# A change to a kernel

A Trainium2 kernel in raw Bass. Each change is traced through the code before it is run; then its result is given, and at the end why.

## The inputs

From the reference program:

~~~python
kernel_name = 'mk_gnn_preln_d4_gnn_r32_dc3f7c'
~~~

The reference program's inputs, by name, type and shape:

~~~text
x: float32 [50000, 96]
src: int32 [50000]
dst: int32 [50000]
edge_attr_32: float32 [50000, 32]
edge_attr_96: float32 [50000, 96]
edge_weight: float32 [50000]
L0_gnn_Wq: float32 [96, 96]
L0_gnn_bq: float32 [96]
L0_gnn_Wk: float32 [96, 96]
L0_gnn_bk: float32 [96]
L0_gnn_We: float32 [96, 96]
L0_gnn_be: float32 [96]
L0_gnn_Wv: float32 [96, 96]
L0_gnn_bv: float32 [96]
L1_gnn_mW1: float32 [128, 96]
L1_gnn_mb1: float32 [96]
L1_gnn_mW2: float32 [96, 96]
L1_gnn_mb2: float32 [96]
L1_gnn_gW1: float32 [128, 96]
L1_gnn_gb1: float32 [96]
L1_gnn_gW2: float32 [96, 1]
L1_gnn_gb2: float32 [1]
L1_gnn_uW1: float32 [192, 96]
L1_gnn_ub1: float32 [96]
L1_gnn_uW2: float32 [96, 96]
L1_gnn_ub2: float32 [96]
L1_gnn_ln_g: float32 [96]
L1_gnn_ln_b: float32 [96]
L3_gnn_W: float32 [96, 96]
L3_gnn_b: float32 [96]
~~~

## The kernel

This version passes the check below. Parts that the changes do not touch are left out, as marked.

~~~python
from contextlib import ExitStack
import concourse.bass as bass
from concourse import mybir
P = 128
N = 50000
D = 96
HEADS = 8
HD = D // HEADS
ED = 32
CH = -(-N // (P * 8)) * 8
J = 8
NB = CH // J
# ... lines 13 to 21 left out
CHS = CH + J
SLOTS = P * CHS
YW = 2 * D + 5
NX = NB + 1
# ... lines 26 to 41 left out
class Own:
    def __init__(self, eng, sem, per_step=0):
        self.eng, self.sem, self.per_step = eng, sem, per_step
        self.first, self.base, self.n = 0, 0, 0
    def loop(self):
        self.first, self.n = self.n, 0
    def step(self, index):
        self.base, self.n = index * self.per_step + self.first, 0
    def add(self, ins):
        ins.then_inc(self.sem, 1)
        self.n += 1
    def settle(self):
        self.eng.wait_ge(self.sem, self.base + self.n)
    def do(self, ins):
        self.add(ins)
        self.settle()
    def end(self):
        assert self.n == self.per_step, (self.n, self.per_step)
# ... lines 60 to 69 left out
def after(eng, sem, count):
    if isinstance(count, int) and count < 1:
        return
    eng.wait_ge(sem, count)
# ... lines 74 to 108 left out
def program(nc, x, src, dst, edge_attr_32, edge_attr_96, edge_weight,
            Wq, bq, Wk, bk, We, be, Wv, bv,
            mW1, mb1, mW2, mb2, gW1, gb1, gW2, gb2, uW1, ub1, uW2, ub2, ln_g, ln_b, W3, b3, out):
    V, A, T, G = nc.vector, nc.scalar, nc.tensor, nc.gpsimd
# ... lines 113 to 135 left out
    with outer:
# ... lines 137 to 140 left out
        s_stream = [Stream([nc.alloc_semaphore(name=f"gathered{k}_{h}") for h in range(K)]) for k in range(3)]
        s_single = nc.alloc_semaphore(name="gathered_single")
        of_pass = []
        def sem(name):
# ... lines 145 to 155 left out
        def sems(name):
            return [sem(f"{name}_{h}") for h in range(2)]
        def quad(name):
            return [sem(f"{name}_{h}") for h in range(K)]
        def cols(t, b):
            return t[:, bass.ds(b * J, J)]
# ... lines 162 to 200 left out
        s_w = sem("weights_loaded")
# ... lines 202 to 231 left out
        iroot = sb("iroot", [P, CHS], F32, nodes)
# ... lines 233 to 235 left out
        def ln_stats(dve, own, b, xin, st, mv, s_mv):
# ... lines 237 to 244 left out
            last.then_inc(s_mv, 1)
        def ln_root(act, b, mv, rn, s_mv, s_sd):
            after(act, s_mv, b + 1)
            A.activation(rn[:, 2, :], mv[:, :, 1], ACT.Sqrt, bias=eps[:]).then_inc(s_sd, 1)
        def ln_scale(dve, own, b, mv, rn, s_sd, s_rn):
            after(dve, s_sd, b + 1)
            own.do(V.reciprocal(rn[:, 0, :], rn[:, 2, :]))
            V.scalar_tensor_tensor(out=rn[:, 1, :], in0=mv[:, :, 0], scalar=-1.0, in1=rn[:, 0, :],
                                   op0=ALU.mult, op1=ALU.mult).then_inc(s_rn, 1)
        def ln_norm(act, b, xin, to, rn, s_rn, func):
            after(act, s_rn, b + 1)
            for j in range(J):
                last = A.activation(to[:, j, :], xin[:, j, :], func, scale=rn[:, 0, j:j + 1], bias=rn[:, 1, j:j + 1])
            return last
        def gather_rows(act, n, h, index, b, s_ix, s_free):
            s_free.wait(act, h, 16 * J * n)
            A.copy(idx_s[:, h, :], cols(index, b)).then_inc(s_ix, 1)
# ... lines 262 to 267 left out
        def scan_step(dve, own, h, w, g, S, slots=2, s_s=None, done=None):
# ... lines 269 to 281 left out
        with ExitStack() as ph:
# ... lines 283 to 311 left out
            s_pad, s_in, s_tail = sem("padding_set"), sem("edges_loaded"), sem("tails_written")
            s_iota, s_zero, s_v, s_diag, s_pf = (sem("iotas"), sem("zeros_set"), sem("graph_vector"),
                                                 sem("diag_ready"), sem("first_broadcast"))
            s_b, s_pc, s_bc = sem("b_and_ends"), sem("carry_summed"), sem("rows_broadcast")
            s_r, s_q = sem("degrees_ready"), sem("degree_roots")
# ... lines 317 to 445 left out
        with ExitStack() as p0:
# ... lines 447 to 451 left out
            mv = sb("n0_mv", [P, K, 2 * J, 2], F32, p0)
            rn = sb("n0_rn", [P, K, 3, 2 * J], F32, p0)
# ... lines 454 to 456 left out
            s_x, s_g, s_st, s_sh, s_sx = (quad("n0_x_in"), s_stream[0], quad("n0_stored"), quad("n0_h_stored"),
                                          quad("n0_own_stored"))
            s_ix, s_mv, s_sd, s_rn, s_h, s_tp, s_tc, s_kf, s_kd, s_one = map(sem, (
                "n0_rows_set", "n0_stats", "n0_root", "n0_scale", "n0_h_ready", "n0_tp_full", "n0_tp_copied",
                "n0_kv_full", "n0_kv_copied", "n0_ones"))
            s_own1, s_own2, s_kz, s_wf, s_wc = map(sem, (
                "n0_vector_stats", "n0_vector_scale", "n0_pointers_zeroed", "n0_weights_full", "n0_weights_copied"))
            with nc.Block() as block:
                @block.sync
                def _(sp):
# ... lines 467 to 478 left out
                    def store_turned(b, n, h):
                        after(sp, s_tc, 2 * b + 2)
                        sp.sem_inc(s_turn_s)
                        sp.dma_start(turned_of(hT_t, b), hT[0:D, h].rearrange("d g e -> d (g e)")
                                     ).then_inc(s_st[h], 16)
                    def store_kv(b, n, h):
                        after(sp, s_kd, 4 * b + 4)
                        sp.sem_inc(s_turn_s)
                        sp.dma_start(rows_of(kv_t, 0, b), kv[:, h]).then_inc(s_st[h], 16)
                    skewed(sp, (1, store_own), (3, store_turned), (2, store_h), (4, store_kv), (-2, load))
                    for h in range(K):
                        sp.wait_ge(s_sx[h], 16 * OF[h])
                        sp.wait_ge(s_sh[h], 32 * OF[h])
                        sp.wait_ge(s_st[h], 32 * OF[h])
# ... lines 493 to 526 left out
                def _(act):
# ... lines 528 to 543 left out
                    def turned(b, n, h):
                        after(act, s_kf, 4 * b - 12)
                        act.wait_ge(s_st[h], 32 * n)
# ... lines 547 to 552 left out
                def _(dve):
# ... lines 554 to 556 left out
                    def stats(b, n, h):
# ... lines 558 to 569 left out
                        last.then_inc(s_mv, 1)
# ... lines 571 to 574 left out
                    def copy(b, n, h):
                        dve.wait_ge(s_st[h], 32 * n)
# ... lines 577 to 581 left out
        with ExitStack() as p0:
# ... lines 583 to 591 left out
            yx = sb("d1_yx", [P, K, J, 2 * D], F32, p0)
            st = sb("d1_st", [P, 2, J, 6], F32, p0)
            mv = sb("d1_mv", [P, K, J, 2], F32, p0)
            rn = sb("d1_rn", [P, K, 3, J], F32, p0)
            mv2 = sb("d1_mv2", [P, K, J, 2], F32, p0)
            rn2 = sb("d1_rn2", [P, K, 3, J], F32, p0)
# ... lines 598 to 602 left out
            s_ea, s_ht, s_h0, s_x, s_se, s_st, s_sc = (
                quad("d1_ea_in"), quad("d1_turned_in"), quad("d1_h0_in"), quad("d1_x_in"),
                quad("d1_e_stored"), quad("d1_stored"), s_stream[0])
            s_te, s_tc, s_eo, s_ee, s_pu, s_ut, s_po, s_hs = map(sems, (
                "d1_te_full", "d1_te_copied", "d1_eo_full", "d1_e_ready", "d1_pu_full", "d1_gelu",
                "d1_po_full", "d1_h_ready"))
            s_sl, s_one, s_mv, s_sd, s_rn, s_ln, s_x2, s_mv2, s_sd2, s_rn2, s_y0 = map(sem, (
                "d1_slots", "d1_ones", "d1_stats", "d1_root", "d1_scale", "d1_ln_ready", "d1_x2_ready", "d1_stats2",
                "d1_root2", "d1_scale2", "d1_y0_ready"))
            s_own1, s_own2, s_own3, s_own4, s_own5 = map(sem, (
                "d1_vector_stats", "d1_vector_scale", "d1_vector_x2", "d1_vector_stats2", "d1_vector_scale2"))
            with nc.Block() as block:
                @block.sync
                def _(sp):
# ... lines 617 to 639 left out
                    def store(b, n, h):
                        after(sp, s_y0, b + 1)
                        sp.sem_inc(s_turn_s)
                        sp.dma_start(rows_of(x2n_t, 0, b), yx[:, h, :, D:2 * D]).then_inc(s_st[h], 16)
                        for t in y_t:
                            sp.dma_start(rows_of(t, 0, b), yx[:, h, :, 0:D]).then_inc(s_st[h], 16)
                    skewed(sp, (6, store_e), (2, load_x), (-2, load), (7, store), (0, load_h0), (-2, load_turned))
                    for h in range(K):
                        sp.wait_ge(s_se[h], 16 * OF[h])
                        sp.wait_ge(s_st[h], 48 * OF[h])
# ... lines 650 to 705 left out
                def _(act):
                    def slots(b, n, h):
                        s_sc.wait(act, h, 16 * J * n)
                        A.copy(idx_s[:, h, :], cols(seg_i, b)).then_inc(s_sl, 1)
                        A.copy(seg_s[:, h], cols(seg, b)).then_inc(s_sl, 1)
# ... lines 711 to 716 left out
                    def gelu(g):
                        def run(b, n, h):
                            after(act, s_po[g], b - 1)
                            after(act, s_pu[g], b + 1)
                            A.activation(uT[0:D, h % 2, g, :], pu[g][0:D, :], ACT.Gelu, bias=c_u1[:]
                                         ).then_inc(s_ut[g], 1)
                        return run
                    def norm(b, n, h):
                        after(act, s_x2, b - 3)
                        ln_norm(act, b, hs[:, h], ln[:, h], rn[:, h], s_rn, ACT.Identity).then_inc(s_ln, 1)
                    def norm2(b, n, h):
                        act.wait_ge(s_st[h], 48 * n)
                        ln_norm(act, b, yx[:, h, :, D:2 * D], yx[:, h, :, 0:D], rn2[:, h], s_rn2, ACT.Relu
                                ).then_inc(s_y0, 1)
# ... lines 731 to 735 left out
                def _(dve):
# ... lines 737 to 744 left out
                    def add(g):
                        def run(b, n, h):
                            c = slice(4 * g, 4 * g + 4)
                            after(dve, s_ln, b - 3)
                            dve.wait_ge(s_h0[h], 16 * (n + 1))
                            after(dve, s_po[g], b + 1)
                            V.tensor_tensor(hs[:, h, c, :], h0[:, h, c, :], po[g][:], ALU.add).then_inc(s_hs[g], 1)
                        return run
                    def stats(b, n, h):
                        after(dve, s_hs[0], b + 1)
                        after(dve, s_hs[1], b + 1)
                        after(dve, s_rn, b - 3)
                        after(dve, s_mv, b)
                        ln_stats(dve, own1, b, hs[:, h], st[:, 0], mv[:, h], s_mv)
                    def scale(b, n, h):
                        after(dve, s_ln, b - 3)
                        own2.step(b)
                        ln_scale(dve, own2, b, mv[:, h], rn[:, h], s_sd, s_rn)
                    def update(b, n, h):
                        own3.step(b)
                        after(dve, s_ln, b + 1)
                        own3.do(V.tensor_tensor(ln[:, h], ln[:, h], r_all[:, 0:1, :].to_broadcast([P, J, D]), ALU.mult))
                        own3.do(V.tensor_tensor(ln[:, h], ln[:, h], r_all[:, 1:2, :].to_broadcast([P, J, D]), ALU.add))
                        own3.end()
                        dve.wait_ge(s_x[h], 48 * (n + 1))
                        dve.wait_ge(s_st[h], 48 * n)
                        V.tensor_tensor(yx[:, h, :, D:2 * D], xs[:, h], ln[:, h], ALU.add).then_inc(s_x2, 1)
                    def stats2(b, n, h):
                        after(dve, s_x2, b + 1)
                        after(dve, s_rn2, b - 3)
                        after(dve, s_mv2, b)
                        ln_stats(dve, own4, b, yx[:, h, :, D:2 * D], st[:, 1], mv2[:, h], s_mv2)
                    def scale2(b, n, h):
                        after(dve, s_y0, b - 3)
                        own5.step(b)
                        ln_scale(dve, own5, b, mv2[:, h], rn2[:, h], s_sd2, s_rn2)
                    skewed(dve, (3, scale), (3, evict(1)), (2, add(0)), (4, scale2), (2, stats), (3, update),
                           (0, evict(0)), (1, add(1)), (3, stats2))
        s_sc.close(OF)
        retire()
        with ExitStack() as p1:
# ... lines 786 to 804 left out
            mv = sb("e0_mv", [P, K, J, 2], F32, p1)
            rn = sb("e0_rn", [P, K, 3, J], F32, p1)
# ... lines 807 to 814 left out
            s_td, s_dc, s_qf, s_qk, s_tp, s_tc, s_uf, s_uc, s_sb, s_su = map(sems, (
                "e0_td_full", "e0_td_copied", "e0_q_full", "e0_q_by_k", "e0_tp_full", "e0_tp_copied", "e0_u_full",
                "e0_u_ready", "e0_xb_stored", "e0_u_stored"))
            s_ix, s_ms, s_pe, s_ke, s_rs, s_sc, s_ex, s_rd, s_s, s_rz, s_ho, s_x1, s_xb, s_mv, s_sd, s_rn, s_h = map(sem, (
# ... lines 819 to 821 left out
            s_own1, s_own2, s_own3, s_own4, s_v, s_cr, s_x0, s_one = map(sem, (
# ... lines 823 to 826 left out
            with nc.Block() as block:
                @block.sync
                def _(sp):
# ... lines 830 to 861 left out
                    skewed(sp, (9, store_u), (5, store_xb), (6, store_h), (4, edges_only(store_sums)),
                           (-1, edges_only(load_e)), (0, edges_only(load_x)), (-1, edges_only(load_hd)), total=NX)
                    for h in range(2):
                        sp.wait_ge(s_sb[h], 16 * (NX // 2))
                        sp.wait_ge(s_su[h], 16 * (NX // 2))
# ... lines 867 to 884 left out
                def _(pe):
# ... lines 886 to 925 left out
                    skewed(pe, (5, turn(0)), (0, edges_only(turn_dst(0))), (6, start_update(1)),
                           (1, edges_only(query(0))), (4, turn(1)), (-1, edges_only(turn_dst(1))),
                           (0, edges_only(query(1))), (5, start_update(0)), (3, edges_only(carry)), total=NX)
                @block.scalar
                def _(act):
                    def slots(b, n, h):
                        gather_rows(act, n, h, src_i, b, s_ix, s_g)
                    def masks(b, n, h):
                        after(act, s_s, b - 3)
                        A.copy(scan_s[:, h], cols(scan, b)).then_inc(s_ms, 1)
                    def keep(b, n, h):
                        s_g.wait(act, h, 16 * J * (n + 1))
                        A.copy(cols(ptr_e, b).unsqueeze(2), gk[:, h, :, 0:1]).then_inc(s_pe, 1)
# ... lines 939 to 951 left out
                    def norm(b, n, h):
# ... lines 953 to 955 left out
                        ln_norm(act, b, x1[:, h], hh[:, h], rn[:, h], s_rn, ACT.Relu).then_inc(s_h, 1)
# ... lines 957 to 968 left out
                    skewed(act, (-2, edges_only(masks)), (4, turned(1)), (1, edges_only(exps)), (6, start_keep(1)),
                           (-4, edges_only(slots)), (0, edges_only(keep)), (3, norm), (4, turned(0)),
                           (-1, edges_only(dst_turned(0))), (-1, edges_only(dst_turned(1))), (5, start_keep(0)),
                           (2, lambda b, n, h: ln_root(act, b, mv[:, h], rn[:, h], s_mv, s_sd)), total=NX)
                @block.vector
                def _(dve):
                    own1, own2, own3, own4, first = (
                        Own(dve, s_own1, J - 1), Own(dve, s_own2, 1), Own(dve, s_own3, 1),
                        Own(dve, s_own4, 1), Own(dve, s_v))
# ... lines 978 to 981 left out
                    def per_head(w):
                        return w.unsqueeze(3).to_broadcast([P, J, HEADS, HD])
# ... lines 984 to 1024 left out
                    def reciprocals(b, n, h):
                        own4.step(b)
                        own4.do(V.tensor_scalar(rz[:], S[:, h, :, D:WZ], 1e-6, None, ALU.add))
                        V.reciprocal(rz[:], rz[:]).then_inc(s_rz, 1)
# ... lines 1029 to 1034 left out
                    def add(b, n, h):
                        dve.wait_ge(s_x[h], 16 * (n + 1))
                        after(dve, s_h, b - 3)
                        after(dve, s_xb, b - 3)
                        V.tensor_tensor(x1[:, h], ho[:], xs[:, h], ALU.add).then_inc(s_x1, 1)
                    def first_sums(b, n, h):
# ... lines 1041 to 1050 left out
                        first.do(V.reciprocal(Z[:, D:WZ], Z[:, D:WZ]))
                        v = Z[:, 0:D].rearrange("p (a d) -> p a d", d=HD)
                        first.do(V.tensor_tensor(v, v, Z[:, D:WZ].unsqueeze(2).to_broadcast([P, HEADS, HD]), ALU.mult))
# ... lines 1054 to 1059 left out
                    def stats(b, n, h):
                        after(dve, s_x1, b + 1)
                        after(dve, s_rn, b - 3)
                        after(dve, s_mv, b)
                        ln_stats(dve, own2, b, x1[:, h], st, mv[:, h], s_mv)
                    def bias(b, n, h):
                        after(dve, s_sb[h % 2], 16 * pairs_before(n, h))
                        V.tensor_tensor(xb[:, h % 2], x1[:, h], r_all[:, 1:2, :].to_broadcast([P, J, D]), ALU.add
                                        ).then_inc(s_xb, 1)
                    def scale(b, n, h):
                        after(dve, s_h, b - 3)
                        own3.step(b)
                        ln_scale(dve, own3, b, mv[:, h], rn[:, h], s_sd, s_rn)
                    skewed(dve, (2, edges_only(messages)), (2, edges_only(sums)), (2, edges_only(reciprocals)),
                           (1, edges_only(keys)), (2, edges_only(normalise)), (1, edges_only(by_query(1))),
                           (1, edges_only(by_query(0))), (3, scale), (1, edges_only(scores)), (1, edges_only(clip)),
                           (2, update), (2, stats), (2, bias), total=NX)
        s_g.close(OF)
        retire()
        with ExitStack() as p3:
# ... lines 1080 to 1093 left out
            yx = sb("e1_yx", [P, K, J, 2 * D], F32, p3)
            st = sb("e1_st", [P, 2, J, 6], F32, p3)
            mv = sb("e1_mv", [P, K, J, 2], F32, p3)
            rn = sb("e1_rn", [P, K, 3, J], F32, p3)
            mv2 = sb("e1_mv2", [P, K, J, 2], F32, p3)
            rn2 = sb("e1_rn2", [P, K, 3, J], F32, p3)
            tp = ps("e1_tp", [P, 4 * P], p3)
            pm = ps("e1_pm", [P, 4 * P], p3)
            pg = ps("e1_pg", [P, 4 * P], p3)
            po = [ps(f"e1_po{g}", [P, 4, D + 1], p3) for g in range(2)]
            pu = ps("e1_pu", [P, 4 * P], p3)
            pv = [ps(f"e1_pv{g}", [P, 4, D], p3) for g in range(2)]
            s_e, s_g, s_ss, s_u, s_h1, s_xb, s_st = (
                quad("e1_ea_in"), s_stream[0], quad("e1_sums_stored"), quad("e1_u0_in"), quad("e1_h1_in"),
                quad("e1_xb_in"), quad("e1_stored"))
            s_po, s_th, s_pd, s_pv, s_hs = map(sems, (
                "e1_po_full", "e1_gate_tanh", "e1_gated", "e1_pv_full", "e1_h_ready"))
# ... lines 1111 to 1120 stand in the diff
            with nc.Block() as block:
                @block.sync
                def _(sp):
                    def load(b, n, h):
                        after(sp, s_tp, 2 * b - 6)
                        load_padded(sp, xe[:, h, :, 0:ED], edge_attr_32, e32_tail, b, s_e[h])
                    def load_u(b, n, h):
                        after(sp, s_pr, b - 1)
                        sp.sem_inc(s_turn_s)
                        sp.dma_start(u0[:, h % 2], slots_of(u0_t, 0, b)).then_inc(s_u[h], 16)
                    def load_h1(b, n, h):
                        after(sp, s_hs[0], b - 1)
                        after(sp, s_hs[1], b - 1)
                        sp.sem_inc(s_turn_s)
                        sp.dma_start(h1[:, h % 2], slots_of(h1_t, ROWS, b)).then_inc(s_h1[h], 16)
                    def load_xb(b, n, h):
                        after(sp, s_x2, b - 1)
# ... lines 1138 to 1143 left out
                    def store(b, n, h):
                        after(sp, s_y0, b + 1)
                        sp.sem_inc(s_turn_s)
                        sp.dma_start(slots_of(x2s_t, 0, b), yx[:, h, :, D:2 * D]).then_inc(s_st[h], 16)
                        sp.dma_start(slots_of(y_t[1], ROWS, b), yx[:, h, :, 0:D]).then_inc(s_st[h], 16)
                    skewed(sp, (6, load_u), (16, store), (0, edges_only(load)), (9, load_h1), (11, load_xb),
                           (7, edges_only(store_sums)), total=NX)
                    for h in range(K):
                        sp.wait_ge(s_st[h], 32 * OFX[h])
# ... lines 1153 to 1168 left out
                def _(pe):
# ... lines 1170 to 1202 left out
                    def turn_gelu(g):
                        def run(b, n, h):
                            after(pe, s_gr, b + 1)
                            after(pe, s_ut, 2 * b + g)
                            for j in range(4):
                                last = T.transpose(pu[0:D, j * P:(j + 1) * P], ur[:, h % 2, 4 * g + j, :], ident[:])
                            last.then_inc(s_ta, 1)
                        return run
                    def outer_layer(g):
                        def run(b, n, h):
                            after(pe, s_ut, 2 * b + 1 + g)
# ... lines 1214 to 1223 left out
                    skewed(pe, (3, hidden_m(0)), (7, turn_gelu(0)), (3, hidden_g(0)), (3, hidden_m(1)),
                           (3, hidden_g(1)), (4, edges_only(message(1))), (2, edges_only(turn(0))),
                           (4, edges_only(message(0))), (2, edges_only(turn(1))), (8, outer_layer(1)),
                           (7, turn_gelu(1)), (8, outer_layer(0)), (6, edges_only(carry)), total=NX)
                @block.scalar
                def _(act):
                    def slots(b, n, h):
                        gather_rows(act, n, h, row_e, b, s_ix, s_g)
                    def masks(b, n, h):
                        after(act, s_s, b - 3)
                        A.copy(scan_s[:, h], cols(scan, b)).then_inc(s_ms, 1)
# ... lines 1235 to 1257 left out
                            A.activation(gate[:, h, 4 * g:4 * g + 4, :], po[g][:, :, D:D + 1], ACT.Tanh,
                                         scale=0.5).then_inc(s_th[g], 1)
                        return edges_only(run)
                    def gelu(b, n, h):
                        after(act, s_pr, b + 1)
                        A.activation(ur[:, h % 2], ur[:, h % 2], ACT.Gelu).then_inc(s_gr, 1)
                    def gelu_turned(g):
                        def run(b, n, h):
                            after(act, s_pv[g], b - 1)
                            after(act, s_ta, 2 * b + 1 + g)
                            A.copy(uT[0:D, h % 2, g, :], pu[0:D, :]).then_inc(s_ut, 1)
                        return run
# ... lines 1270 to 1290 stand in the diff
                            c = slice(4 * g, 4 * g + 4)
                            after(dve, s_s, b - 1)
                            after(dve, s_th[g], b + 1)
                            V.scalar_tensor_tensor(out=g_[:, h % 2, c, :], in0=gate[:, h, c, :].to_broadcast([P, 4, D]),
                                                   scalar=1.0, in1=po[g][:, :, 0:D], op0=ALU.add, op1=ALU.mult
                                                   ).then_inc(s_pd[g], 1)
                        return edges_only(run)
                    def sums(b, n, h):
                        after(dve, s_pd[0], b + 1)
                        after(dve, s_pd[1], b + 1)
                        own.step(b)
                        after(dve, s_ms, b + 1)
                        dve.wait_ge(s_ss[h], 16 * n)
                        after(dve, s_pr, b - 3)
# ... lines 1305 to 1313 left out
                    def first_sums(b, n, h):
# ... lines 1315 to 1317 left out
                        after(dve, s_pr, b - 3)
                        V.tensor_tensor(S[:, h, 0, :], Z[:, 0:D], pm[:, 0:D], ALU.add).then_inc(s_s, 1)
                    def total(b, n, h):
                        (first_sums if isinstance(b, int) and b == NB else sums)(b, n, h)
                    def hidden(b, n, h):
                        after(dve, s_s, b + 1)
                        dve.wait_ge(s_u[h], 16 * (n + 1))
                        after(dve, s_ta, 2 * b - 2)
                        V.tensor_tensor(ur[:, h % 2], S[:, h], u0[:, h % 2], ALU.add).then_inc(s_pr, 1)
                    def add(g):
                        def run(b, n, h):
                            c = slice(4 * g, 4 * g + 4)
                            after(dve, s_ln, b - 1)
                            dve.wait_ge(s_h1[h], 16 * (n + 1))
                            after(dve, s_pv[g], b + 1)
                            V.tensor_tensor(hs[:, h % 2, c, :], h1[:, h % 2, c, :], pv[g][:], ALU.add
                                            ).then_inc(s_hs[g], 1)
                        return run
                    def stats(b, n, h):
                        after(dve, s_hs[0], b + 1)
                        after(dve, s_hs[1], b + 1)
                        after(dve, s_rn, b - 3)
                        after(dve, s_mv, b)
                        ln_stats(dve, own2, b, hs[:, h % 2], st[:, 0], mv[:, h], s_mv)
                    def scale(b, n, h):
                        after(dve, s_ln, b - 3)
                        own3.step(b)
                        ln_scale(dve, own3, b, mv[:, h], rn[:, h], s_sd, s_rn)
                    def update(b, n, h):
                        own4.step(b)
                        after(dve, s_ln, b + 1)
                        v = ln[:, h % 2]
                        own4.do(V.tensor_tensor(v, v, r_all[:, 0:1, :].to_broadcast([P, J, D]), ALU.mult))
                        own4.end()
                        dve.wait_ge(s_xb[h], 16 * (n + 1))
                        dve.wait_ge(s_st[h], 32 * n)
# ... lines 1354 to 1372 stand in the diff
                    first.do(V.tensor_scalar(z0[:], zx[:, 0:D], ALPHA, None, ALU.mult))
        s_g.close(OF)
        retire()
        def wide(t, b, k):
            return cols(t, b)[:, :, k:k + 1].to_broadcast([P, J, D])
        def first_slots(table, first):
            return table[first:first + SLOTS, :].rearrange("(p j) d -> p j d", p=P)[:, CH, :]
        def finish_round(dve, own, s_cr, count, before, s_z, pc):
            own.do(V.tensor_tensor(Z[:, 0:D], F[:, 0:D], before, ALU.add))
            own.add(V.memset(F[:], 0.0))
            dve.wait_ge(s_cr, count)
            own.do(V.tensor_tensor(Z[:, 0:D], Z[:, 0:D], pc[:], ALU.add))
            V.scalar_tensor_tensor(out=zs[:], in0=Z[:, 0:D], scalar=zx[:, 2 * D:2 * D + 1], in1=z0[:], op0=ALU.mult,
                                   op1=ALU.add).then_inc(s_z, 1)
        with ExitStack() as p5:
# ... lines 1388 to 1402 left out
            mv = sb("d3_mv", [P, K, J, 2], F32, p5)
            rn = sb("d3_rn", [P, K, 3, J], F32, p5)
# ... lines 1405 to 1408 left out
            s_g, s_yo, s_cx, s_st, s_xn, s_sz, s_so = (
                s_stream[0], quad("r0_own_in"), quad("r0_start_stored"), quad("r0_stored"), quad("d3_in"),
                quad("d3_z_stored"), quad("d3_out_stored"))
            s_ix, s_ms, s_ck, s_cy, s_cu, s_ss, s_up, s_y, s_own, s_v, s_cr, s_zv, s_zo = map(sem, (
                "r0_rows_set", "r0_masks_set", "r0_start_term", "r0_start_sum", "r0_start_added", "r0_sums", "r0_summed", "r0_values", "r0_vector",
                "r0_vector_first", "r0_carry", "r0_first_values", "r0_first_stored"))
            s_x3, s_xo, s_mv, s_sd, s_rn, s_h, s_tp, s_tc, s_pz, s_z, s_o, s_own1, s_own2 = map(sem, (
                "d3_x3", "d3_x3_biased", "d3_stats", "d3_root", "d3_scale", "d3_h_ready", "d3_tp_full", "d3_tp_copied", "d3_po_full",
                "d3_z_ready", "d3_out_ready", "d3_vector_stats", "d3_vector_scale"))
            s_t = sem("d3_tail_stored")
            out_v = out[0:FULL * CH, :].rearrange("(p j) d -> p j d", j=CH)
            with nc.Block() as block:
                @block.sync
                def _(sp):
# ... lines 1423 to 1435 left out
                    def store_y(b, n, h):
                        after(sp, s_y, b + 1)
                        sp.sem_inc(s_turn_s)
                        sp.dma_start(slots_of(y_t[0], ROWS, b), ys[:, h]).then_inc(s_st[h], 16)
# ... lines 1440 to 1451 left out
                    sp.dma_start(y_t[0][ROWS:ROWS + SLOTS, :].rearrange("(p j) d -> p j d", p=P)[:, CH + 1:CHS, :],
                                 zeros[:, 0:D].unsqueeze(1).to_broadcast([P, J - 1, D])).then_inc(s_zo, 16)
# ... lines 1454 to 1457 left out
                    for h in range(K):
                        sp.wait_ge(s_cx[h], 16 * OF[h])
                        sp.wait_ge(s_st[h], 16 * OF[h])
# ... lines 1461 to 1480 left out
                    def add(b, n, h):
                        after(pe, s_ss, b + 1)
                        for g in range(2):
                            last = T.matmul(pu[h % 2][g][:], ident[:], S[:, h % 2, 4 * g:4 * g + 4, :], start=False, stop=True)
                        last.then_inc(s_up, 1)
# ... lines 1486 to 1504 left out
                def _(act):
                    def slots(b, n, h):
                        gather_rows(act, n, h, row_e, b, s_ix, s_g)
                        after(act, s_ss, b - 3)
                        A.copy(scan_s[:, h], cols(scan, b)).then_inc(s_ms, 1)
                    def begin(b, n, h):
# ... lines 1511 to 1513 left out
                        for j in range(J):
                            last = A.activation(cs[:, h, j, :], yo[:, h, j, :], ACT.Copy, scale=cols(kc_e, b)[:, j, 1:2])
                        last.then_inc(s_ck, 1)
                    def value(b, n, h):
                        act.wait_ge(s_st[h], 16 * n)
                        after(act, s_up, b + 1)
                        for j in range(J):
                            last = A.activation(ys[:, h, j, :], pu[h % 2][j // 4][:, j % 4, :], ACT.Copy,
                                                scale=cols(kc_e, b)[:, j, 0:1])
                        last.then_inc(s_y, 1)
                    def norm(b, n, h):
                        after(act, s_tp, 2 * b - 2)
                        ln_norm(act, b, x3[:, h], h3[:, h % 2], rn[:, h], s_rn, ACT.Relu).then_inc(s_h, 1)
# ... lines 1527 to 1537 left out
                    skewed(act, (-2, slots), (0, copy), (2, value),
                           (-4, lambda b, n, h: ln_root(act, b, mv[:, h], rn[:, h], s_mv, s_sd)),
                           (0, begin), (-3, norm), (-2, turned))
                @block.vector
                def _(dve):
                    own, first = Own(dve, s_own, 2 * J - 1), Own(dve, s_v)
                    own1, own2 = Own(dve, s_own1, 1), Own(dve, s_own2, 1)
# ... lines 1545 to 1553 left out
                    def add(b, n, h):
                        dve.wait_ge(s_xn[h], 32 * (n + 1))
                        after(dve, s_h, b - 3)
                        after(dve, s_xo, b - 3)
                        V.tensor_tensor(x3[:, h], xn[:, h], yn[:, h], ALU.add).then_inc(s_x3, 1)
                        after(dve, s_x3, b + 1)
                        after(dve, s_rn, b - 3)
                        ln_stats(dve, own1, b, x3[:, h], st, mv[:, h], s_mv)
                    def scale(b, n, h):
                        after(dve, s_h, b - 3)
                        own2.step(b)
                        ln_scale(dve, own2, b, mv[:, h], rn[:, h], s_sd, s_rn)
                    def bias(b, n, h):
                        after(dve, s_o, b - 3)
                        V.tensor_tensor(xo[:, h], x3[:, h], r_all[:, 2:3, :].to_broadcast([P, J, D]), ALU.add
# ... lines 1569 to 1583 left out
        with ExitStack() as p6:
# ... lines 1585 to 1591 left out
            s_v, s_ix, s_g, s_up, s_s, s_st, s_ss = (sem("r_vector"), sem("r_rows_set"), s_stream[2],
                                                     sem("r_summed"), sem("r_values"), sem("r_stored"), sem("r_sums"))
            s_c, s_h = sems("r_start_loaded"), quad("r_values_loaded")
            s_end = [sem(f"r_last_gathered_{k}") for k in range(2)]
            s_pu, s_pv = sem("r_last_parts_summed"), sem("r_last_parts_scaled")
            LB = NB - 1
            LEFT = 16 * len(s_end)
            s_cr, s_z, s_zo, s_fv = (sem("r_carry"), sem("r_first_values"), sem("r_first_stored"),
                                     sem("r_vector_first"))
# ... lines 1601 to 1624 left out
            with nc.Block() as block:
                @block.sync
                def _(sp):
                    def one(r, odd):
                        to = y_t[1 - odd]
                        def load(b, n, h):
                            if isinstance(r, int) and r == 0:
                                sp.dma_start(cols(H, b), slots_of(y_t[0], ROWS, b)).then_inc(s_h[h], 16)
# ... lines 1633 to 1635 left out
                        def store(b, n, h):
                            if is_last(b):
                                after(sp, s_pv, r + 1)
                                sp.sem_inc(s_turn_s)
                                sp.dma_start(slots_of(to, ROWS, b)[:, 0:J - 1, :], cols(H, b)[:, 0:J - 1, :]
                                             ).then_inc(s_st, 16)
                                after(sp, s_s, r * NB + b + 1)
                                sp.sem_inc(s_turn_s)
                                sp.dma_start(slots_of(to, ROWS, b)[:, J - 1, :], cols(H, b)[:, J - 1, :]
                                             ).then_inc(s_st, 16)
# ... lines 1646 to 1648 left out
                            sp.dma_start(slots_of(to, ROWS, b), cols(H, b)).then_inc(s_st, 16)
# ... lines 1650 to 1655 left out
                    sp.wait_ge(s_st, 16 * MID * (NB + 1))
                    sp.wait_ge(s_zo, 16 * MID)
                @block.gpsimd
                def _(pool):
                    def one(r, odd):
                        after(pool, s_st, 16 * (NB + 1) * r)
# ... lines 1662 to 1678 left out
                def _(pe):
                    def one(r, odd):
                        def start(b, n, h):
# ... lines 1682 to 1688 left out
                            for to, c in parts:
                                T.matmul(to, ident[:], cols(H, b)[:, c, :], start=True, stop=False)
                                T.matmul(to, ident[:], cs[:, h % 2, c, :], start=False, stop=False)
                        def add(b, n, h):
                            if is_last(b):
                                after(pe, s_v, r * per_round + b * per_batch + 8)
                                T.matmul(pu[h % 2][0][:], ident[:], S[:, h % 2, 0:4, :], start=False, stop=True
                                         ).then_inc(s_pu, 1)
                                after(pe, s_v, r * per_round + b * per_batch + 14)
                                T.matmul(pu[h % 2][1][:, 0:3, :], ident[:], S[:, h % 2, 4:7, :], start=False, stop=True
                                         ).then_inc(s_pu, 1)
                                after(pe, s_ss, r * NB + b + 1)
                                T.matmul(pc[:], B[:], S[:, h % 2, J - 1, :], start=True, stop=True).then_inc(s_cr, 1)
                                T.matmul(p_end[:], ident[:], S[:, h % 2, J - 1, :], start=False, stop=True
                                         ).then_inc(s_up, 1)
                                return
                            after(pe, s_ss, r * NB + b + 1)
                            for g in range(2):
                                last = T.matmul(pu[h % 2][g][:], ident[:], S[:, h % 2, 4 * g:4 * g + 4, :],
                                                start=False, stop=True)
                            last.then_inc(s_up, 1)
# ... lines 1710 to 1713 left out
                def _(act):
                    def one(r, odd):
                        def slots(b, n, h):
                            s_g.wait(act, h, gathered(r, n, h))
                            A.copy(idx_s[:, h, :], cols(row_e, b)).then_inc(s_ix, 1)
                            after(act, s_ss, r * NB + b - 3)
                            A.copy(scan_s[:, h], cols(scan, b)).then_inc(s_ix, 1)
                        def value(b, n, h):
                            if not is_last(b):
                                after(act, s_up, r * NB + b + 1)
                            v, k = cols(H, b), cols(kc_e, b)
# ... lines 1725 to 1766 left out
        with ExitStack() as p7:
# ... lines 1768 to 1778 left out
            mv = sb("l_mv", [P, K, J, 2], F32, p7)
            rn = sb("l_rn", [P, K, 3, J], F32, p7)
# ... lines 1781 to 1786 left out
            s_ld, s_x2, s_sx, s_sz = quad("l_loaded"), quad("l_x2_in"), quad("l_x3_stored"), quad("l_z_stored")
            s_ix, s_ms, s_ss, s_up, s_xv, s_v, s_fv, s_cr, s_zv = map(sem, (
                "l_rows_set", "l_masks_set", "l_sums", "l_summed", "l_values", "l_vector", "l_vector_first",
                "l_carry", "l_first_values"))
            s_x3, s_mv, s_sd, s_rn, s_h, s_tp, s_tc, s_pz, s_z, s_own1, s_own2 = map(sem, (
                "l_x3", "l_stats", "l_root", "l_scale", "l_h_ready", "l_tp_full", "l_tp_copied", "l_po_full",
                "l_z_ready", "l_vector_stats", "l_vector_scale"))
            with nc.Block() as block:
                @block.sync
                def _(sp):
# ... lines 1797 to 1800 left out
                    def load_x2(b, n, h):
                        after(sp, s_x3, b - 3)
                        sp.dma_start(x2[:, h], slots_of(x2s_t, 0, b)).then_inc(s_x2[h], 16)
# ... lines 1804 to 1829 left out
                    def add(b, n, h):
                        after(pe, s_ss, b + 1)
                        for g in range(2):
                            last = T.matmul(pu[h % 2][g][:], ident[:], S[:, h % 2, 4 * g:4 * g + 4, :],
                                            start=False, stop=True)
                        last.then_inc(s_up, 1)
                        if isinstance(b, int) and b == NB - 1:
                            pe.wait_ge(s_xv, NB - 1)
                            T.matmul(pc, B[:], S[:, h % 2, J - 1, :], start=True, stop=True).then_inc(s_cr, 1)
# ... lines 1839 to 1855 left out
                def _(act):
                    def slots(b, n, h):
                        s_g.wait(act, h, 16 * J * n)
                        A.copy(idx_s[:, h, :], cols(row_e, b)).then_inc(s_ix, 1)
                        after(act, s_ss, b - 3)
                        A.copy(scan_s[:, h], cols(scan, b)).then_inc(s_ms, 1)
# ... lines 1862 to 1868 left out
                    def norm(b, n, h):
                        after(act, s_tp, 2 * b - 2)
                        ln_norm(act, b, x3[:, h], h3[:, h % 2], rn[:, h], s_rn, ACT.Relu).then_inc(s_h, 1)
# ... lines 1872 to 1887 left out
                def _(dve):
# ... lines 1889 to 1900 left out
                    def add(b, n, h):
                        dve.wait_ge(s_sx[h], 16 * n)
                        after(dve, s_h, b - 3)
                        if isinstance(b, int) and b == NB:
                            finish_round(dve, first, s_cr, 1, zs[:], s_zv, pc)
                            dve.wait_ge(s_zv, 1)
                            V.scalar_tensor_tensor(out=x3[:, h, 0, :], in0=zs[:], scalar=rz[:], in1=zx[:, D:2 * D],
                                                   op0=ALU.mult, op1=ALU.add).then_inc(s_x3, 1)
                        else:
                            after(dve, s_xv, b + 1)
                            dve.wait_ge(s_x2[h], 16 * (n + 1))
                            V.tensor_tensor(x3[:, h], xv[:, h % 2], x2[:, h], ALU.add).then_inc(s_x3, 1)
                        after(dve, s_x3, b + 1)
                        after(dve, s_rn, b - 3)
                        ln_stats(dve, own1, b, x3[:, h], st[:, h], mv[:, h], s_mv)
# ... lines 1916 to 1922 left out
        with ExitStack() as p8:
# ... lines 1924 to 1931 left out
            s_ix, s_io, s_ms, s_o, s_own, s_v, s_cr = map(sem, (
                "e3_rows_set", "e3_out_rows_set", "e3_masks_set", "e3_out_ready", "e3_vector", "e3_vector_first",
                "e3_carry"))
            with nc.Block() as block:
# ... lines 1936 to 1966 left out
                def _(act):
                    def slots(b, n, h):
                        s_g.wait(act, h, 16 * J * n)
                        A.copy(idx_s[:, h, :], cols(row_e, b)).then_inc(s_ix, 1)
                        after(act, s_o, b - 3)
                        A.copy(scan_s[:, h], cols(scan, b)).then_inc(s_ms, 1)
                    def out_slots(b, n, h):
                        s_d.wait(act, h, 16 * J * n)
                        A.copy(dst_s[:, h, :], cols(out_e, b)).then_inc(s_io, 1)
                    skewed(act, (-2, edges_only(slots)), (1, out_slots), total=NX)
                @block.vector
                def _(dve):
# ... lines 1979 to 1981 left out
                    def finish(b, n, h):
# ... lines 1983 to 2004 left out
                        V.tensor_tensor(v, v, r_all[:, 2:3, :].to_broadcast([P, w, D]), ALU.add).then_inc(s_o, 1)
# ... lines 2006 to 2031 left out
~~~

## The check

Each version is built for the chip and then run in the instruction-level simulator with its race detector on. The run must end, and the outputs must be finite and agree with the reference within bounds. A version can fail by a data race, a semaphore race, a deadlock, NaN or inf, wrong values, a read of memory that it has not written, or a refusal by the build. The simulator fills memory that was never written with NaN and refuses most reads of bytes that still belong to an earlier tile.

## Change 1, to the kernel above

~~~diff
--- before.py
+++ after.py
@@ -1111,10 +1111,9 @@
             s_ix, s_ms, s_s, s_tp, s_tc, s_pm, s_pg, s_mt, s_gt = map(sem, (
                 "e1_rows_set", "e1_masks_set", "e1_sums", "e1_tp_full", "e1_tp_copied", "e1_pm_full", "e1_pg_full",
                 "e1_m_gelu", "e1_g_gelu"))
-            s_pr, s_gr, s_ta, s_ut, s_mv, s_sd, s_rn, s_ln, s_x2, s_mv2, s_sd2, s_rn2, s_sn, s_y0 = map(sem, (
+            s_pr, s_gr, s_ta, s_ut, s_mv, s_sd, s_rn, s_ln, s_x2, s_mv2, s_sd2, s_y0 = map(sem, (
                 "e1_hidden", "e1_hidden_gelu", "e1_gelu_turned", "e1_gelu_copied", "e1_stats",
-                "e1_root", "e1_scale", "e1_ln_ready", "e1_x2_ready", "e1_stats2", "e1_root2", "e1_scale2",
-                "e1_scale2_by_degree", "e1_y0_ready"))
+                "e1_root", "e1_scale", "e1_ln_ready", "e1_x2_ready", "e1_stats2", "e1_root2", "e1_y0_ready"))
             s_own, s_own2, s_own3, s_own4, s_own5, s_own6, s_one, s_cr, s_v = map(sem, (
                 "e1_vector_scan", "e1_vector_stats", "e1_vector_scale", "e1_vector_x2",
                 "e1_vector_stats2", "e1_vector_scale2", "e1_ones", "e1_carry", "e1_vector_first"))
@@ -1270,21 +1269,17 @@
                     def norm(b, n, h):
                         after(act, s_x2, b - 1)
                         ln_norm(act, b, hs[:, h % 2], ln[:, h % 2], rn[:, h], s_rn, ACT.Identity).then_inc(s_ln, 1)
-                    def norm2(b, n, h):
-                        act.wait_ge(s_st[h], 32 * n)
-                        ln_norm(act, b, yx[:, h, :, D:2 * D], yx[:, h, :, 0:D], rn2[:, h], s_sn, ACT.Relu
-                                ).then_inc(s_y0, 1)
                     skewed(act, (5, tanh(1)), (3, gelu_m(0)), (2, edges_only(masks)), (7, gelu_turned(0)),
                            (5, tanh(0)), (3, gelu_g(0)), (10, norm), (3, gelu_g(1)), (3, gelu_m(1)),
                            (-2, edges_only(slots)), (2, edges_only(turned(0))), (6, gelu),
-                           (9, lambda b, n, h: ln_root(act, b, mv[:, h], rn[:, h], s_mv, s_sd)), (13, norm2),
+                           (9, lambda b, n, h: ln_root(act, b, mv[:, h], rn[:, h], s_mv, s_sd)),
                            (11, lambda b, n, h: ln_root(act, b, mv2[:, h], rn2[:, h], s_mv2, s_sd2)),
                            (7, gelu_turned(1)), (2, edges_only(turned(1))), total=NX)
                 @block.vector
                 def _(dve):
                     own, own2, own3, own4, own5, own6, first = (
                         Own(dve, s_own, J - 1), Own(dve, s_own2, 1), Own(dve, s_own3, 1),
-                        Own(dve, s_own4, 1), Own(dve, s_own5, 1), Own(dve, s_own6, 2), Own(dve, s_v))
+                        Own(dve, s_own4, 1), Own(dve, s_own5, 1), Own(dve, s_own6, 3), Own(dve, s_v))
                     first.do(V.memset(S[:], 0.0))
                     def gated(g):
                         def run(b, n, h):
@@ -1354,19 +1349,24 @@
                         V.tensor_tensor(yx[:, h, :, D:2 * D], xb[:, h % 2], v, ALU.add).then_inc(s_x2, 1)
                     def stats2(b, n, h):
                         after(dve, s_x2, b + 1)
-                        after(dve, s_rn2, b - 3)
+                        after(dve, s_y0, b - 3)
                         after(dve, s_mv2, b)
                         ln_stats(dve, own5, b, yx[:, h, :, D:2 * D], st[:, 1], mv2[:, h], s_mv2)
-                    def scale2(b, n, h):
-                        after(dve, s_y0, b - 3)
+                    def norm2(b, n, h):
                         own6.step(b)
-                        ln_scale(dve, own6, b, mv2[:, h], rn2[:, h], s_sd2, s_rn2)
-                        after(dve, s_rn2, b + 1)
-                        own6.add(V.tensor_tensor(rn2[:, h, 0, :], rn2[:, h, 0, :], cols(iroot, b), ALU.mult))
+                        after(dve, s_mv2, b + 1)
+                        dve.wait_ge(s_st[h], 32 * n)
+                        own6.add(V.tensor_tensor(yx[:, h, :, 0:D], yx[:, h, :, D:2 * D],
+                                                 mv2[:, h, :, 0:1].to_broadcast([P, J, D]), ALU.subtract))
+                        after(dve, s_sd2, b + 1)
+                        own6.do(V.reciprocal(rn2[:, h, 0, :], rn2[:, h, 2, :]))
+                        own6.do(V.tensor_tensor(rn2[:, h, 0, :], rn2[:, h, 0, :], cols(iroot, b), ALU.mult))
                         own6.end()
-                        V.tensor_tensor(rn2[:, h, 1, :], rn2[:, h, 1, :], cols(iroot, b), ALU.mult).then_inc(s_sn, 1)
+                        V.scalar_tensor_tensor(out=yx[:, h, :, 0:D], in0=yx[:, h, :, 0:D], scalar=0.0,
+                                               in1=rn2[:, h, 0, :].unsqueeze(2).to_broadcast([P, J, D]),
+                                               op0=ALU.max, op1=ALU.mult).then_inc(s_y0, 1)
                     skewed(dve, (10, scale), (11, update), (6, hidden), (9, add(1)), (9, add(0)), (9, stats),
-                           (5, gated(1)), (12, scale2), (5, gated(0)), (11, stats2), (5, total), total=NX)
+                           (5, gated(1)), (12, norm2), (5, gated(0)), (11, stats2), (5, total), total=NX)
                     dve.wait_ge(s_y0, NX)
                     first.add(V.tensor_copy(zx[:, 0:2 * D], yx[:, NB % K, 0, :]))
                     first.do(V.tensor_copy(zx[:, 2 * D:YW], kc_e[:, CH, :]))
~~~

### Trace

1. The diff, in order.
- Semaphore list of phase e1: `s_rn2` and `s_sn` go, with the names `e1_scale2` and `e1_scale2_by_degree`.
- Scalar queue: `norm2` (skew 13) goes, with its wait on `s_st[h]`, its wait on `s_sn` and its increment of `s_y0`.
- `Own(dve, s_own6, 2)` becomes 3.
- `stats2` waits on `s_y0` instead of `s_rn2`.
- `scale2` becomes a Vector `norm2`. It touches `yx`, `mv2`, `rn2` rows 0 and 2, `iroot`, `s_own6`, `s_mv2`, `s_st`, `s_sd2` and `s_y0`, and no longer rn2 row 1.
- The Vector skew entry (12, scale2) becomes (12, norm2).

2. Unpacking. The new left side is pr, gr, ta, ut, mv, sd, rn, ln, x2, mv2, sd2, y0: 12 targets. The strings are hidden, hidden_gelu, gelu_turned, gelu_copied, stats, root, scale, ln_ready, x2_ready, stats2, root2, y0_ready: also 12, each in its place. The printed e1 code has no further use of `s_sn` or `s_rn2`. Lines 1235 to 1257 and some others are left out, so a use there cannot be excluded from print, but the removed blocks hold both ends of the printed pairs.

3. Arithmetic. The old result was Relu(x·r + (−mean·r)), with r = iroot/sd. The new one is max(x − mean, 0)·r. Are the two equal? They are for r ≥ 0. The sd comes from `ACT.Sqrt` with `eps` as bias, so its reciprocal is positive. `iroot` is filled in left-out lines; its name and `s_q = sem("degree_roots")` point to an inverse square root of a degree, which is not negative. In `scalar_tensor_tensor`, `op0=ALU.max` acts on in0 and 0.0, then `op1=ALU.mult` on the result and in1, the order that `ln_scale` uses with −1·mean·r. The subtraction is in0 − in1 = x − mean, and `mv[:, :, 0]` is the mean in `ln_scale`. The values agree up to rounding.

4. Shapes and legality. `yx[:, h, :, 0:D]` is [P, 8, 96]. `mv2[:, h, :, 0:1]` is [P, 8, 1], broadcast to [P, 8, 96]. `rn2[:, h, 0, :]` is [P, 8], unsqueezed to [P, 8, 1] and broadcast. `cols(iroot, b)` is [P, 8]. CH = 49·8 = 392, NB = 49, NX = 50, CHS = 400; for b = 49 the columns are 392 to 399, inside `iroot`. All operands are F32 in SBUF and each starts at partition 0, so the quadrant hazard that the Trainium skill's Vector engine page describes does not arise. The final instruction is in place with the same pattern on in0 and out. Its second tensor input takes the other read port, so the split-half 2-port mode that endangers overlapping operands is not available.

5. Count of `s_own6`. For b = 0, `step` gives base 0; the subtract makes n = 1 without a wait; the reciprocal makes n = 2 and waits for ≥ 2; the multiplication makes n = 3 and waits for ≥ 3; `end()` asserts 3 == 3. For b = 20, base is 60 and the waits are 62 and 63. For b = 49, base is 147 and the waits are 149 and 150. Can the wait for 3b+2 be met without the subtract? The only increments up to then are 3b earlier ones, the subtract and the reciprocal, so both are complete. The final instruction reads `yx` from the subtract and rn2 row 0 from the multiplication, and both have been waited on. The skill says the drain does not make such a same-engine read safe; these semaphores do.

6. Inputs of the subtract. `yx[..., D:2D]` comes from `update(b)`, which increments `s_x2`; `stats2(b)` waits for `s_x2` ≥ b+1 at Vector step b+11, and `norm2(b)` is at step b+12. `mv2` comes from `ln_stats`, whose last instruction increments `s_mv2`; the line `after(dve, s_mv2, b + 1)` stands before the subtract. That is the same completion that `ln_root` uses on the Scalar engine. Closed.

7. Does the subtract overwrite `yx[..., 0:D]` while the store of b−4 reads it? Slot h is reused every K items, with K = 4 as the b−3 waits imply. Item b = 4 has n = 1 and waits `s_st[h]` ≥ 32; each store round adds two 16s. Item 0 has n = 0. For b = 49, n = 12 and the wait is 384. The full count of both DMAs is needed, and no later store on this slot can be in flight, since it needs `s_y0` from the present item. The wait is sound.

8. Root row. The reciprocal reads rn2 row 2 after `s_sd2` ≥ b+1. May the root of item b overwrite row 2 while `norm2(b-4)` still reads it? `ln_root(b)` waits for `s_mv2` ≥ b+1, which needs `stats2(b)`; that waited for `s_y0` ≥ b−3, the completion of `norm2(b-4)`. For b = 4 this is `s_y0` ≥ 1, item 0 finished. The same chain protects row 0 from being rewritten by the reciprocal of b while the final instruction of b−4 reads it.

9. `mv2` reuse. `stats2(b)` overwrites what the subtract and the root of b−4 read. `s_y0` ≥ b−3 includes the subtract and, through the `s_sd2` wait in `norm2(b-4)`, the root. The retargeted wait therefore covers both readers. `st[:, 1]` is still guarded by `s_mv2` ≥ b.

10. `update(b)` rewrites `yx[..., D:2D]`. Its readers for b−4 are stats2, the subtract and the store. It waits for `s_st[h]` ≥ 32·n, and that store was issued after `s_y0` ≥ b−3. All are done.

11. Store side. `after(sp, s_y0, b + 1)` now meets one increment per item from the Vector queue, carried by the last write of 0:D. The half D:2D was complete earlier through `s_x2`. Every increment of `s_y0` now comes from one queue, in item order, and the Scalar one has gone, so no double count exists. The final total is 50 = NX, which `dve.wait_ge(s_y0, NX)` needs before `zx` is copied.

12. Could the new queue placement form a cycle? At Vector step b+12, `norm2(b)` waits for the root of b, at Scalar step b+11. What precedes that on the Scalar queue includes norm of item b+1 (scale at Vector step b+11), gelu of b+5 (hidden at step b+11) and root of b+2 (stats at step b+11). None needs Vector step b+12. The `s_st` wait has already been passed by `update(b)` at step b+11. That store, item b−4, comes at Sync step b+12, behind `load_u(b+6)`, which wants `s_pr` ≥ b+5: `hidden(b+4)` at Vector step b+10. Earlier Sync entries include `load_xb(b)`, needing `update(b-2)`, and `store_sums(b+4)`, needing total at Vector step b+9. `s_y0` ≥ b−3 comes from `norm2(b-4)` at Vector step b+8, before the waiting update. `stats2(b)` wants `norm2(b-4)`, three steps back. Near the end, b = 49, the same gaps hold. No cycle is seen.

13. Weighing. The riskiest new access is the Vector write to `yx[:, h, :, 0:D]`, against the old store and against the final in-place read. `dve.wait_ge(s_st[h], 32 * n)` closes the first, and the two `own6.do` waits close the second. The removed `s_rn2` guard is replaced by a stronger one. What remains open is the sign of `iroot` and the unseen lines. The forecast is that the version passes.

Verdict before the run: it passes the check (chance of passing: 93 in 100).

### Result

The version passed the check. It also gave the right result on a Trainium2 chip.

## Why change 1 passed

A near version failed with a data race:

~~~text
RaceCondition: Single-core race (core 0)
READ(e1_mv2) without proper synchronization with prior op WRITE(e1_mv2) which is DVE instruction #8515, but this READ is only synchronized with DVE instructions through #8514.
Prior Instruction I-16471 : DVE BNStatsAggregate out=[dt.float32@e1_mv2_set+16:[[64, 128], [1, 2]]] in=[dt.float32@e1_st_set+48:[[96, 128], [1, 6]]] 
Current Instruction I-16480 : DVE TensorTensor wait:S[e1_stored_1]>=384 out=[dt.float32@e1_yx_set+1536:[[6144, 128], [192, 8], [1, 96]]] in=[dt.float32@e1_yx_set+1632:[[6144, 128], [192, 8], [1, 96]], dt.float32@e1_mv2_set+16:[[64, 128], [2, 8], [0, 96]]] op=AluOpType.subtract  update:S[e1_vector_scale2]++1
~~~

From that version to this one:

~~~diff
--- before.py
+++ after.py
@@ -1355,4 +1355,5 @@
                     def norm2(b, n, h):
                         own6.step(b)
+                        after(dve, s_mv2, b + 1)
                         dve.wait_ge(s_st[h], 32 * n)
                         own6.add(V.tensor_tensor(yx[:, h, :, 0:D], yx[:, h, :, D:2 * D],
~~~

The weak place is `norm2`'s first instruction. It reads `mv2[:, h, :, 0:1]`, which the aggregate instructions of `ln_stats` wrote on the same Vector queue; the last instruction there increments `s_mv2`. The root of item b waits for `s_mv2`, but `norm2` reaches `after(dve, s_sd2, b + 1)` only after the subtract. `after(dve, s_mv2, b + 1)` in front of the subtract supplies the order.

The near version lacks that line. Its message pairs BNStatsAggregate I-16471, a write of two elements of `e1_mv2` at offset 16, the first of slot 1 (DVE #8515), with the subtract I-16480, synchronized only through #8514. The wait `e1_stored_1` >= 384 is 32·12 on slot 1, so the item is b = 49. It covers the old stores of the slot and says nothing of `mv2`. The message names this last item; likely, in earlier trips later Vector work waited on further Vector completions before `norm2`.

The rule comes from the message, and the Trainium skill's Vector engine page agrees: the drain does not make a same-engine read-after-write safe.

The rest holds in the code. `own6.do` waits for 3b+2 and 3b+3, which cover the subtract and the two rn2 writes. `after(dve, s_y0, b - 3)` in `stats2` guards the reuse of `mv2` and `rn2`. `dve.wait_ge(s_st[h], 32 * n)` guards the `yx` slot.

The trace in hindsight. The forecast was right. Step 6 decided it: it names `after(dve, s_mv2, b + 1)` before the subtract as the order for `mv2`, the line whose absence made the near version race. Step 13 ranks the `yx` write as the riskiest access instead; the near run points to the `mv2` read. The recount agrees: 12 names, 12 strings, waits 149 and 150 for b = 49, and 384 for the stores, as the message prints. Step 3 rested on the left-out fill of `iroot`; the passing result settles that its values suit the max-then-multiply form for these inputs. Step 2 left unseen uses of `s_rn2` and `s_sn` open, and step 12 saw no cycle; the pass settles both.

To carry over. When a computation moves onto the engine that produced its input, check that a wait that covers the producer's completion, or an explicit drain, stands before its first read. A wait for a store of another buffer, if nothing makes that store follow the producer's completion, or a root wait placed after the read, does not order it.
